# A change to a kernel

A Trainium2 kernel in raw Bass. Each change is traced through the code before it is run; then its result is given, and at the end why.

## The inputs

From the reference program:

~~~python
kernel_name = 'mk_vit_tower_cls_d1_tok_img1024_r4_01a92c'
~~~

The reference program's inputs, by name, type and shape:

~~~text
x: float32 [16, 96, 96, 3]
cls_tok: float32 [1, 1, 256]
L0_tok_W_proj: float32 [256, 768]
L0_tok_b_proj: float32 [256]
L0_tok_pos_emb: float32 [36, 256]
L0_attn_Wq: float32 [256, 256]
L0_attn_Wk: float32 [256, 256]
L0_attn_Wv: float32 [256, 256]
L0_attn_Wo: float32 [256, 256]
L0_attn_bo: float32 [256]
L0_attn_betas: float32 [1, 4, 1, 1]
L0_attn_mem: float32 [4, 64, 64]
L0_attn_z: float32 [4, 64, 1]
L0_ffn_ln_gamma: float32 [256]
L0_ffn_ln_beta: float32 [256]
L0_ffn_router_w: float32 [8, 256]
L0_ffn_w12: float32 [8, 2048, 256]
L0_ffn_w3: float32 [8, 256, 1024]
~~~

## The kernel

This version passes the check below. Parts that the changes do not touch are left out, as marked.

~~~python
from contextlib import ExitStack
import numpy as np
import concourse.bass as bass
from concourse import mybir
F32 = mybir.dt.float32
F32R = mybir.dt.float32r
BF16 = mybir.dt.bfloat16
U32 = mybir.dt.uint32
ALU = mybir.AluOpType
ACT = mybir.ActivationFunctionType
AX_X = mybir.AxisListType.X
P = 128
D = 256
KD = D // P
IMAGES, SIDE, PATCH, CHANNELS = 16, 96, 16, 3
NPATCH = (SIDE // PATCH) ** 2
S = NPATCH + 1
T = IMAGES * S
KE = PATCH * PATCH * CHANNELS // P
IMG_PER_GROUP = P // S
G_ROWS = IMG_PER_GROUP * S
GROUPS = -(-T // G_ROWS)
ROWS = [min(G_ROWS, T - g * G_ROWS) for g in range(GROUPS)]
HEADS, HD = 4, 64
HALF = T // 2
EXPERTS, TOPK = 8, 2
# ... lines 27 to 34 stand in the diff
EPS = 1e-5
# ... lines 36 to 71 stand in the diff
        def sb1(name, shape, dt=F32):
            return dense.enter_context(nc.sbuf_tensor(name, shape, dt))
        pos = sb1("pos", [G_ROWS, D])
        bias = sb1("bias", [G_ROWS, D])
        ident_bf = sb1("ident_bf", [G_ROWS, G_ROWS], BF16)
# ... lines 77 to 83 stand in the diff
        def in_x_space(rows, a, b, c):
            start = x_taken[0]
            x_taken[0] += a * b * c
            return x_flat[0:rows, start:start + a * b * c].rearrange("p (a b c) -> p a b c", a=a, b=b)
# ... lines 88 to 95 stand in the diff
        head_rows = sb1("head_rows", [2 * HEADS, 2, P])
        head_rows_r = sb1("head_rows_r", [2 * HEADS, 2, P], F32R)
        gate = sb1("gate", [G_ROWS, HEADS])
        keep = sb1("keep", [G_ROWS, HEADS])
        h = sb1("h", [G_ROWS, GROUPS, D])
        hn = sb1("hn", [G_ROWS, GROUPS, D])
# ... lines 102 to 117 left out
        den_split = sb1("den_split", [G_ROWS, GROUPS, 2, HEADS], F32R)
        denT = sb1("denT", [2 * HEADS, T], F32R)
        memgate = in_x_space(P, 1, 2, HALF)[:, 0]
        probs = in_x_space(G_ROWS, 2, HEADS, G_ROWS)
        probsT = in_x_space(G_ROWS, 2, HEADS, G_ROWS)
# ... lines 123 to 130 stand in the diff
        mv2 = sb1("mv2", [G_ROWS, GROUPS, 2])
        var1 = sb1("var1", [G_ROWS, GROUPS])
        var2 = sb1("var2", [G_ROWS, GROUPS])
        rstd1 = sb1("rstd1", [G_ROWS, GROUPS])
        rstd2 = sb1("rstd2", [G_ROWS, GROUPS])
# ... lines 136 to 148 stand in the diff
        in_ident = sem("in_ident")
        in_w = sem("in_w")
# ... lines 151 to 161 left out
        in_ffn = sem("in_ffn")
# ... lines 163 to 198 left out
        h2_done = sem("h2_done")
        h2_stored = sem("h2_stored")
# ... lines 201 to 226 stand in the diff
        hid_done = sem("hid_done")
        down_done = sem("down_done")
        yT_done = sem("yT_done")
        y_in_psum = sem("y_in_psum")
        yw_done = [sem(f"yw_done{s}") for s in range(2)]
        scattered = [[sem(f"scattered{b}_{s}") for s in range(2)] for b in range(2)]
        def cols(g):
            return slice(g * G_ROWS, g * G_ROWS + ROWS[g])
        WIDE = [(m, n) for m in range(2) for n in range(2)]
        def half(n):
            return slice(n * HALF, (n + 1) * HALF)
        S_BANK = ((0, 1), (2, 3))
# ... lines 239 to 245 stand in the diff
            for g in range(GROUPS):
                sp.dma_start(x_sb[:, g, :, :], xT[g]).then_inc(in_x[g], 16)
                if g == 0:
                    sp.dma_start(pos[:, :], pos_cls).then_inc(in_pos, 16)
                    sp.dma_start(bias[:, :], bias_rows).then_inc(in_pos, 16)
            sp.dma_start(mask[:, :], c_mask).then_inc(in_attn, 16)
            sp.dma_start(bo_b[:, :], bo.partition_broadcast(G_ROWS)).then_inc(in_attn, 16)
            sp.dma_start(gate[:, :], betas.partition_broadcast(G_ROWS)).then_inc(in_attn, 16)
# ... lines 254 to 274 stand in the diff
                sp.dma_start(w12[e % 3][:, :], w12T[e]).then_inc(w12_in[e % 3], 16)
                sp.wait_ge(down_done, FC * (e - 1))
                sp.dma_start(w3[e % 2][:, :, :], w3T[e]).then_inc(w3_in[e % 2], 16)
            for b in range(2):
                for s in range(2):
                    sp.wait_ge(scattered[b][s], 16 * EXPERTS // 2)
            sp.wait_ge(h2_stored, 16 * GROUPS)
        @block.tensor
        def _(pe):
            E_BANK, T_BANK, V_BANK = (0, 1), (2, 3), (4, 5)
            def embed(g):
# ... lines 286 to 291 left out
                for k in range(KE):
# ... lines 293 to 297 left out
                    mm = pe.matmul(o, x_lo[g % 2][:, k, :], wp_hi[:, k, :], start=False, stop=(k == KE - 1))
                mm.then_inc(embed_done, 1)
            def turn_hn(g):
# ... lines 301 to 306 left out
                for k in range(KD):
                    tr = pe.transpose(bank[T_BANK[g % 2]][:, k * P:k * P + R], hn[0:R, g, k * P:(k + 1) * P], ident[0:R, 0:R])
                tr.then_inc(hnT_in_psum, 1)
            def value(g):
# ... lines 311 to 319 left out
                for k in range(KD):
                    pe.matmul(o, hnT_hi[:, k, full], w_hi[:, 2, k, :], start=(k == 0), stop=False)
                    pe.matmul(o, hnT_hi[:, k, full], w_lo[:, 2, k, :], start=False, stop=False)
                    mm = pe.matmul(o, hnT_lo[:, k, full], w_hi[:, 2, k, :], start=False, stop=(k == KD - 1))
# ... lines 324 to 345 left out
            def memory_den():
                pe.wait_ge(v_done, GROUPS)
                for g in range(GROUPS):
                    R = ROWS[g]
                    for m in range(2):
                        if g == 0 or cols(g - 1).stop <= HALF < cols(g).stop:
                            pe.wait_ge(sq_done, (1 if g == 0 else 2) + 2 * m)
                        mm = pe.matmul(bank[4][0:R, g * HEADS:(g + 1) * HEADS], sqT[:, m, cols(g)], z_sb[:, m, :],
                                       start=(m == 0), stop=(m == 1))
                mm.then_inc(den_in_psum, 1)
            def memory_turn():
                pe.wait_ge(den_done, 1)
                for g in range(GROUPS):
                    R = ROWS[g]
                    b, c = g // (GROUPS // 2), g % (GROUPS // 2) * G_ROWS
                    tr = pe.transpose(bank[4 + b][0:2 * HEADS, c:c + R],
# ... lines 362 to 373 left out
            def score(g):
# ... lines 375 to 380 left out
                for hd in range(HEADS):
                    rows = slice(HD * (hd % 2), HD * (hd % 2) + HD)
                    mm = pe.matmul(bank[S_BANK[g % 2][hd % 2]][0:R, (hd // 2) * R:(hd // 2 + 1) * R], qT[rows, hd // 2, cols(g)],
                                   kT[rows, hd // 2, cols(g)], start=False, stop=True, skip_group_check=True)
                mm.then_inc(s_in_psum, 1)
            def turn_probs(g):
# ... lines 387 to 392 left out
                for hd in range(HEADS):
                    tr = pe.transpose(bank[PT_BANK][0:R, hd * R:(hd + 1) * R], probs[0:R, g % 2, hd, 0:R], ident[0:R, 0:R])
                tr.then_inc(pT_in_psum, 1)
            def attend(g):
# ... lines 397 to 400 left out
                for hd in range(HEADS):
                    rows = slice(HD * (hd % 2), HD * (hd % 2) + HD)
                    mm = pe.matmul(bank[PV_BANK][rows, (hd // 2) * R:(hd // 2 + 1) * R],
                                   v_sb[0:R, g, hd * HD:(hd + 1) * HD], probsT[0:R, g % 2, hd, 0:R], start=True, stop=True)
                mm.then_inc(pv_done, 1)
            def project(g):
# ... lines 407 to 410 left out
                for k in range(2):
                    mm = pe.matmul(bank[WO_BANK][0:R, 0:D], aoT[:, g % 2, k, 0:R], w_sb[:, 3, k, :],
                                   start=(k == 0), stop=(k == 1))
                mm.then_inc(wo_done, 1)
            def turn_xn(g):
# ... lines 416 to 424 stand in the diff
                pe.wait_ge(xnT_done, g + 1)
                for k in range(KD):
# ... lines 427 to 432 stand in the diff
            score(0)
            score(1)
# ... lines 435 to 481 stand in the diff
                for part in range(2):
                    o = bank[GU_BANK[step % len(GU_BANK)]][:, part * NS:(part + 1) * NS]
                    for k in range(KD):
                        mm = pe.matmul(o, w[:, part, k, :], xb[b][:, k, :], start=(k == 0), stop=(k == KD - 1))
                mm.then_inc(gate_up_in_psum, 1)
            def down(e, fc):
# ... lines 488 to 493 left out
                for k in range(KD):
                    mm = pe.matmul(bank[YT_BANK[k]][:, 0:NS], w3[e % 2][:, fc, k * P:(k + 1) * P], hid[:, step % 4, :],
                                   start=(fc == 0), stop=(fc == FC - 1))
                mm.then_inc(down_done, 1)
            def turn_y(e):
                pe.wait_ge(yT_done, KD * (e + 1))
                if e >= 1:
                    pe.wait_ge(yw_done[1], e)
                for s, n in enumerate(TILE_SLOTS):
# ... lines 503 to 516 stand in the diff
                        down(e - 1, FC - 2 + fc)
# ... lines 518 to 525 stand in the diff
        @block.scalar
        def _(act):
            act.dma_start(wp_sb[:, :, :], wpT).then_inc(in_embed, 16)
            act.dma_start(ident[:, :], c_ident).then_inc(in_ident, 16)
# ... lines 530 to 574 left out
            def softmax(t):
# ... lines 576 to 579 left out
                for hd in range(HEADS):
                    a = act.activation(probs[0:R, t % 2, hd, 0:R], bank[S_BANK[t % 2][hd % 2]][0:R, (hd // 2) * R:(hd // 2 + 1) * R], ACT.Exp,
                                       bias=negmax[0:R, t, hd:hd + 1], accum_out=psums[0:R, t, hd:hd + 1])
                a.then_inc(exp_done, 1)
            def copy_probsT(g):
                R = ROWS[g]
                act.wait_ge(pT_in_psum, g + 1)
                if g >= 2:
# ... lines 588 to 604 stand in the diff
            act.activation(denT[:, first:T], bank[5][0:2 * HEADS, 0:T - first], ACT.Copy).then_inc(denT_done, 1)
            softmax(0)
            for n in range(len(WIDE)):
                act.wait_ge(mem_in_psum, n + 1)
                if n >= 2:
# ... lines 610 to 627 stand in the diff
                if step >= 2:
                    act.wait_ge(hid_done, step - 1)
                act.activation(sg[:, step % 2, :], bank[GU_BANK[step % len(GU_BANK)]][:, 0:NS], ACT.Silu).then_inc(silu_done, 1)
            def take_yT(e):
                act.wait_ge(down_done, FC * (e + 1))
                if e >= 1:
                    act.wait_ge(y_in_psum, e)
                for k in range(KD):
# ... lines 636 to 655 stand in the diff
                        outputs(e - 1)
                    if e + 1 < EXPERTS and fc == 6:
# ... lines 658 to 661 left out
        def _(dve):
            steps = [0]
            def then(ins):
                steps[0] += 1
# ... lines 666 to 680 stand in the diff
                dve.tensor_scalar(hn[0:R, g, :], h[0:R, g, :], mv1[0:R, g, 0:1], rstd1[0:R, g:g + 1],
                                  ALU.subtract, ALU.mult).then_inc(hn_done, 1)
            def split_x(g):
                dve.wait_ge(x_hi_done, g + 1)
                dve.tensor_tensor(x_lo[g % 2], x_sb[:, g, :, :], x_hi[g % 2].bitcast(F32), ALU.subtract).then_inc(x_lo_done, 1)
# ... lines 686 to 697 left out
            for g in range(GROUPS):
# ... lines 699 to 706 left out
                dve.tensor_scalar(var1[0:R, g:g + 1], mv1[0:R, g, 1:2], EPS, None, ALU.add).then_inc(var1_done, 1)
# ... lines 708 to 711 left out
                norm1(g)
            split_hnT(GROUPS - 1)
# ... lines 714 to 719 stand in the diff
            then(dve.tensor_scalar(keep[:, :], gate[:, :], -1.0, 1.0, ALU.mult, ALU.add))
            for n, (m, hf) in enumerate(WIDE):
                dve.wait_ge(q_done, n + 1)
                dve.tensor_scalar(qneg[:, m, half(hf)], qT[:, m, half(hf)], 0.0, None, ALU.min).then_inc(qneg_done, 1)
            for n, (m, hf) in enumerate(WIDE):
                dve.wait_ge(qexp_done, n + 1)
                dve.scalar_tensor_tensor(out=sqT[:, m, half(hf)], in0=qT[:, m, half(hf)], scalar=0.0,
                                         in1=qneg[:, m, half(hf)], op0=ALU.max, op1=ALU.add).then_inc(sq_done, 1)
            def row_max(g):
# ... lines 729 to 749 left out
            def normalise(g):
# ... lines 751 to 756 left out
            def add_memory(g):
# ... lines 758 to 765 left out
            def residual(g):
# ... lines 767 to 769 left out
                dve.tensor_tensor(h2[0:R, g, :], bank[WO_BANK][0:R, 0:D], h[0:R, g, :], ALU.add).then_inc(h2_done, 1)
                dve.wait_ge(h2_done, g + 1)
                then(dve.bn_stats(stats[0:R, g, :], h2[0:R, g, :]))
                then(dve.bn_aggr(mv2[0:R, g, :], stats[0:R, g, :]))
# ... lines 774 to 860 stand in the diff
                if step >= 4:
                    dve.wait_ge(down_done, step - 3)
                dve.tensor_tensor(hid[:, step % 4, :], bank[GU_BANK[step % len(GU_BANK)]][:, NS:2 * NS], sg[:, step % 2, :],
                                  ALU.mult).then_inc(hid_done, 1)
# ... lines 865 to 880 stand in the diff
            pool.tensor_tensor(wp_lo[:, KE // 2:KE, :], wp_sb[:, KE // 2:KE, :], wp_hi[:, KE // 2:KE, :].bitcast(F32),
                               ALU.subtract).then_inc(wp_lo_done[1], 1)
            pool.wait_ge(in_pos, 32)
            pool.tensor_tensor(pos[:, :], pos[:, :], bias[:, :], ALU.add).then_inc(pos_done, 1)
            pool.wait_ge(consts_set, 1)
            for g in range(GROUPS):
                R = ROWS[g]
                if g < 3:
                    pool.wait_ge(w_hi_done, g + 1)
                    which = (2, 0, 1)[g]
                    pool.tensor_tensor(w_lo[:, which, :, :], w_sb[:, which, :, :], w_hi[:, which, :, :].bitcast(F32),
                                       ALU.subtract).then_inc(w_lo_done, 1)
# ... lines 893 to 895 left out
            for g in range(GROUPS):
# ... lines 897 to 917 stand in the diff
            for e in range(EXPERTS):
                if e >= 1:
                    for s in range(2):
                        pool.wait_ge(scattered[1 - e % 2][s], 16 * ((e - 1) // 2 + 1))
                for s in range(2):
                    scatter(e, s)
def _constants():
    q = np.arange(G_ROWS)
# ... lines 926 to 938 stand in the diff
    import concourse.bacc as bacc
    from concourse.bass_utils import run_bass_kernel_spmd
    side = SIDE // PATCH
    def to_partitions(a, k):
        return a.reshape(k, P, -1).transpose(1, 0, 2)
# ... lines 944 to 956 left out
    weights = [np.asarray(w).T for w in (L0_attn_Wq, L0_attn_Wk, L0_attn_Wv, L0_attn_Wo)]
    arrays = [
        tokens.transpose(0, 3, 2, 1),
        to_partitions(np.asarray(L0_tok_W_proj).T, KE),
        np.tile(image_rows, (IMG_PER_GROUP, 1)),
# ... lines 962 to 968 stand in the diff
    ] + _constants()
    nc = bacc.Bacc("TRN2", target_bir_lowering=False, num_devices=1)
    inputs, args = {}, []
    for n, a in enumerate(arrays):
        a = np.ascontiguousarray(a)
# ... lines 974 to 979 left out
~~~

## The check

Each version is built for the chip and then run in the instruction-level simulator with its race detector on. The run must end, and the outputs must be finite and agree with the reference within bounds. A version can fail by a data race, a semaphore race, a deadlock, NaN or inf, wrong values, a read of memory that it has not written, or a refusal by the build. The simulator fills memory that was never written with NaN and refuses most reads of bytes that still belong to an earlier tile.

## Change 1, to the kernel above

~~~diff
--- before.py
+++ after.py
@@ -27,8 +27,12 @@
 F = 1024
 FC = F // P
 CAP = -(-T * TOPK * 5 // (4 * EXPERTS))
-NS = CAP + CAP % 2
+NS = CAP
 TILE_SLOTS = (P, NS - P)
+LANES = (P, 48)
+ROW = 288
+TOP_AT, TOPI_AT, TOKEN_AT = D, D + 8, D + 16
+AREA = 640
 SCATTER_ROWS = (P, 64)
 PIECE = 2 * KD * P
 STEPS = EXPERTS * FC
@@ -36,36 +40,34 @@
 FAR = 4096.0
 MASKED = -3.0e38
 def vit_tower(nc, xT, wpT, pos_cls, bias_rows, wqkvoT, bo, betas, mem_diag, z4, gamma, beta, routerT, w12T, w3T,
-              c_mask, c_before, c_ident, c_slots, c_token, c_head, out):
+              c_mask, c_before, c_ident, c_token, c_head, c_expert, c_area, out):
     with ExitStack() as ctx:
         def sb(name, shape, dt=F32):
             return ctx.enter_context(nc.sbuf_tensor(name, shape, dt))
         def sem(name):
             return ctx.enter_context(nc.semaphore(name))
         bank = [ctx.enter_context(nc.psum_tensor(f"bank{i}", [P, 512], F32)) for i in range(8)]
-        slot_iota = sb("slot_iota", [G_ROWS, NS])
+        rows_dram = nc.dram_tensor("token_rows", (EXPERTS * AREA, ROW), F32, kind="Internal").ap()
         expert_iota = sb("expert_iota", [G_ROWS, EXPERTS])
-        token_info = sb("token_info", [G_ROWS, GROUPS])
+        expert_of = sb("expert_of", [P, EXPERTS])
         ident = sb("ident", [P, P])
         h2 = sb("h2", [P, GROUPS, D])
-        xn_hi = sb("xn_hi", [G_ROWS, GROUPS, D], F32R)
-        xn_lo = sb("xn_lo", [G_ROWS, GROUPS, D], F32R)
+        rowbuf = sb("rowbuf", [G_ROWS + 1, GROUPS, ROW])
+        rows_in = sb("rows_in", [P, EXPERTS, 2, ROW])
         logits = sb("logits", [G_ROWS, GROUPS, EXPERTS])
-        top = sb("top", [G_ROWS, GROUPS, 8])
-        top_i = sb("top_i", [G_ROWS, GROUPS, 8], U32)
-        top_f = sb("top_f", [G_ROWS, GROUPS, 8])
-        hot0 = sb("hot0", [G_ROWS, GROUPS, EXPERTS])
-        hot1 = sb("hot1", [G_ROWS, GROUPS, EXPERTS])
-        hot = sb("hot", [G_ROWS, GROUPS, EXPERTS])
-        place = sb("place", [G_ROWS, EXPERTS, GROUPS])
-        gap = sb("gap", [G_ROWS, GROUPS])
-        e1 = sb("e1", [G_ROWS, GROUPS])
-        unused = sb("unused", [G_ROWS, GROUPS])
-        p0 = sb("p0", [G_ROWS, GROUPS])
-        p1 = sb("p1", [G_ROWS, GROUPS])
-        wt = sb("wt", [G_ROWS, EXPERTS, GROUPS])
-        wt1 = sb("wt1", [G_ROWS, EXPERTS, GROUPS])
-        info = sb("info", [G_ROWS, EXPERTS, GROUPS, 4], F32R)
+        hots = sb("hots", [G_ROWS, 2, EXPERTS])
+        hot = sb("hot", [G_ROWS, GROUPS, EXPERTS], BF16)
+        placed = sb("placed", [G_ROWS, 2, EXPERTS])
+        dest = sb("dest", [G_ROWS + 1, GROUPS, 2], U32)
+        before_bf = sb("before_bf", [G_ROWS, G_ROWS], BF16)
+        ones_bf = sb("ones_bf", [G_ROWS, G_ROWS], BF16)
+        area_bf = sb("area_bf", [1, EXPERTS], BF16)
+        gamma_t = sb("gamma_t", [P, KD])
+        beta_t = sb("beta_t", [P, KD])
+        chosen = sb("chosen", [P, 2, EXPERTS, 2])
+        gap = sb("gap", [P, EXPERTS, 2])
+        e1 = sb("e1", [P, EXPERTS, 2])
+        unused = sb("unused", [1, 8])
         w12 = [sb(f"w12_{b}", [P, FC * PIECE]) for b in range(2)]
         w3 = [sb(f"w3_{b}", [P, FC, D]) for b in range(2)]
         dense = ExitStack()
@@ -77,7 +79,6 @@
         mask_bf = sb1("mask_bf", [G_ROWS, G_ROWS], BF16)
         mask = sb1("mask", [G_ROWS, G_ROWS])
         before = sb1("before", [G_ROWS, G_ROWS])
-        ones = sb1("ones", [G_ROWS, G_ROWS])
         x_flat = sb1("x_flat", [P, GROUPS * KE * G_ROWS])
         x_sb = x_flat[:, :].rearrange("p (g k c) -> p g k c", g=GROUPS, k=KE)
         x_taken = [0]
@@ -88,8 +89,7 @@
         wp_sb = sb1("wp_sb", [P, KE, D])
         w_sb = sb1("w_sb", [P, 4, KD, D])
         bo_b = sb1("bo_b", [G_ROWS, D])
-        gamma_b = sb1("gamma_b", [G_ROWS, D])
-        beta_b = sb1("beta_b", [G_ROWS, D])
+        area_row = sb1("area_row", [1, EXPERTS])
         router_sb = sb1("router_sb", [P, KD, EXPERTS])
         mem_bd = sb1("mem_bd", [P, 2, P])
         z_sb = sb1("z_sb", [P, 2, HEADS])
@@ -123,8 +123,6 @@
         negmax = sb1("negmax", [G_ROWS, GROUPS, HEADS])
         psums = sb1("psums", [G_ROWS, GROUPS, HEADS])
         aoT = in_x_space(P, 2, 2, G_ROWS)
-        xg = hn
-        xn = hn
         xnT = sb1("xnT", [P, 2, KD, G_ROWS])
         stats = sb1("stats", [G_ROWS, GROUPS, 6])
         mv1 = sb1("mv1", [G_ROWS, GROUPS, 2])
@@ -136,13 +134,12 @@
         minus_half = sb1("minus_half", [G_ROWS, 1])
         dense.close()
         w12.append(sb("w12_2", [P, FC * PIECE]))
-        pick = sb("pick", [G_ROWS, GROUPS, NS], F32R)
         xb = [sb(f"xb{b}", [P, KD, NS]) for b in range(2)]
         sg = sb("sg", [P, 2, NS])
         hid = sb("hid", [P, 4, NS])
         yT = sb("yT", [P, KD, NS])
-        w_slot = [sb(f"w_slot{b}", [P, 2]) for b in range(2)]
-        slot_token = [sb(f"slot_token{b}", [P, 2], U32) for b in range(2)]
+        w_slot = sb("w_slot", [P, EXPERTS, 2])
+        slot_token = sb("slot_token", [P, EXPERTS, 2], U32)
         yw = [[sb(f"yw{b}_{s}", [P, D]) for s in range(2)] for b in range(2)]
         in_embed = sem("in_embed")
         in_x = [sem(f"in_x{g}") for g in range(GROUPS)]
@@ -201,26 +198,27 @@
         var2_done = sem("var2_done")
         rstd2_done = sem("rstd2_done")
         xn_done = sem("xn_done")
-        xn_hi_done = sem("xn_hi_done")
-        xn_lo_done = sem("xn_lo_done")
         xnT_in_psum = sem("xnT_in_psum")
         xnT_done = sem("xnT_done")
         logits_in_psum = sem("logits_in_psum")
         logits_read = sem("logits_read")
         hot_done = sem("hot_done")
         count_done = sem("count_done")
-        place_done = sem("place_done")
+        dest_done = sem("dest_done")
+        rows_cleared = sem("rows_cleared")
+        area_cleared = sem("area_cleared")
+        rowbuf_set = sem("rowbuf_set")
+        in_token = sem("in_token")
+        rows_sent = sem("rows_sent")
+        rows_back = [sem(f"rows_back{e}") for e in range(EXPERTS)]
         gap_done = sem("gap_done")
         e1_done = sem("e1_done")
-        info_done = sem("info_done")
         dve_step = sem("dve_step")
         slots_cleared = sem("slots_cleared")
         w12_in = [sem(f"w12_in{b}") for b in range(3)]
         w3_in = [sem(f"w3_in{b}") for b in range(2)]
-        pick_done = sem("pick_done")
-        gather_done = sem("gather_done")
+        xT_in_psum = sem("xT_in_psum")
         xb_done = sem("xb_done")
-        slots_in_psum = sem("slots_in_psum")
         slots_done = sem("slots_done")
         gate_up_in_psum = sem("gate_up_in_psum")
         silu_done = sem("silu_done")
@@ -239,7 +237,6 @@
         PT_BANK = 4
         PV_BANK, WO_BANK = 5, 6
         ROUTER_BANK = 7
-        PLACE_BANK = 3
         block = ctx.enter_context(nc.Block())
         @block.sync
         def _(sp):
@@ -254,21 +251,31 @@
             sp.dma_start(z_sb[:, :, :], z4).then_inc(in_attn, 16)
             sp.dma_start(mem_bd[:, :, :], mem_diag).then_inc(in_attn, 16)
             sp.dma_start(head_rows[:, :, :], c_head).then_inc(in_attn, 16)
+            sp.dma_start(gamma_t[:, :], gamma).then_inc(in_ffn, 16)
+            sp.dma_start(beta_t[:, :], beta).then_inc(in_ffn, 16)
+            sp.dma_start(router_sb[:, :, :], routerT).then_inc(in_ffn, 16)
+            sp.dma_start(before[:, :], c_before).then_inc(in_ffn, 16)
+            sp.dma_start(expert_iota[:, :], c_expert.partition_broadcast(G_ROWS)).then_inc(in_ffn, 16)
+            sp.dma_start(expert_of[:, :], c_expert.partition_broadcast(P)).then_inc(in_ffn, 16)
+            sp.dma_start(area_row[:, :], c_area).then_inc(in_ffn, 16)
+            sp.wait_ge(rowbuf_set, 1)
+            sp.dma_start(rowbuf[0:G_ROWS, :, TOKEN_AT], c_token).then_inc(in_token, 16)
+            sp.wait_ge(rows_cleared, 1)
+            clear_rows = 12
+            sp.dma_start(rows_dram.rearrange("(e r) w -> e (r w)", e=EXPERTS)[:, 0:P // EXPERTS * clear_rows * ROW]
+                         .rearrange("e (q c) -> e q c", q=P // EXPERTS),
+                         rows_in[:, 0:clear_rows // 2, :, :].rearrange("p a s w -> p (a s w)")).then_inc(area_cleared, 16)
             for b in range(2):
                 sp.dma_start(w12[b][:, :], w12T[b]).then_inc(w12_in[b], 16)
                 sp.dma_start(w3[b][:, :, :], w3T[b]).then_inc(w3_in[b], 16)
-                if b == 0:
-                    sp.dma_start(gamma_b[:, :], gamma.partition_broadcast(G_ROWS)).then_inc(in_ffn, 16)
-                    sp.dma_start(beta_b[:, :], beta.partition_broadcast(G_ROWS)).then_inc(in_ffn, 16)
-                    sp.dma_start(router_sb[:, :, :], routerT).then_inc(in_ffn, 16)
-                    sp.dma_start(before[:, :], c_before).then_inc(in_ffn, 16)
-                    sp.dma_start(slot_iota[:, :], c_slots.partition_broadcast(G_ROWS)).then_inc(in_ffn, 16)
-                    sp.dma_start(expert_iota[:, :], c_slots[0:EXPERTS].partition_broadcast(G_ROWS)).then_inc(in_ffn, 16)
-                    sp.dma_start(token_info[:, :], c_token).then_inc(in_ffn, 16)
             for g in range(GROUPS):
                 sp.wait_ge(h2_done, g + 1)
                 sp.dma_start(out[g * G_ROWS:g * G_ROWS + ROWS[g], :], h2[0:ROWS[g], g, :]).then_inc(h2_stored, 16)
-            sp.wait_ge(place_done, 1)
+            sp.wait_ge(rows_sent, 16 * 2 * GROUPS)
+            for e in range(EXPERTS):
+                for lo, hi in ((0, P), (P, P + LANES[1]), (P + LANES[1], NS)):
+                    s, at = lo // P, lo % P
+                    sp.dma_start(rows_in[at:at + hi - lo, e, s, :], rows_dram[e * AREA + lo:e * AREA + hi, :]).then_inc(rows_back[e], 16)
             for e in range(2, EXPERTS):
                 if e >= 3:
                     sp.wait_ge(gate_up_in_psum, FC * (e - 2))
@@ -416,9 +423,9 @@
                 R = ROWS[g]
                 pe.wait_ge(xn_done, g + 1)
                 if g >= 1:
-                    pe.wait_ge(logits_read, g)
+                    pe.wait_ge(dest_done, g)
                 for k in range(KD):
-                    tr = pe.transpose(bank[ROUTER_BANK][:, k * P:k * P + R], xn[0:R, g, k * P:(k + 1) * P], ident[0:R, 0:R])
+                    tr = pe.transpose(bank[ROUTER_BANK][:, k * P:k * P + R], rowbuf[0:R, g, k * P:(k + 1) * P], ident[0:R, 0:R])
                 tr.then_inc(xnT_in_psum, 1)
             def route(g):
                 R = ROWS[g]
@@ -427,6 +434,15 @@
                     mm = pe.matmul(bank[ROUTER_BANK][0:R, 2 * P:2 * P + EXPERTS], xnT[:, g % 2, k, 0:R],
                                    router_sb[:, k, :], start=(k == 0), stop=(k == KD - 1))
                 mm.then_inc(logits_in_psum, 1)
+            def count(g):
+                R = ROWS[g]
+                o = bank[ROUTER_BANK][0:R, 2 * P + EXPERTS:2 * P + 2 * EXPERTS]
+                pe.wait_ge(logits_read, g + 1)
+                pe.matmul(o, ones_bf[0:1, 0:R], area_bf[:, :], start=True, stop=False)
+                for past in range(g):
+                    pe.matmul(o, ones_bf[:, 0:R], hot[:, past, :], start=False, stop=False)
+                pe.wait_ge(hot_done, g + 1)
+                pe.matmul(o, before_bf[0:R, 0:R], hot[0:R, g, :], start=False, stop=True).then_inc(count_done, 1)
             memory_den()
             pe.wait_ge(k_done, 4)
             pe.wait_ge(mask_set, 1)
@@ -435,47 +451,24 @@
             memory_turn()
             memory()
             for t in range(GROUPS + 7):
-                for lag, stage in ((6, route), (3, turn_probs), (4, project), (5, turn_xn), (0, score), (3, attend)):
+                for lag, stage in ((6, route), (3, turn_probs), (4, project), (6, count), (5, turn_xn), (0, score), (3, attend)):
                     if 0 <= t - lag < GROUPS and not (stage == score and t - lag < 2):
                         stage(t - lag)
-            pe.wait_ge(hot_done, 1)
-            for g in range(GROUPS - 1):
-                later = GROUPS - 1 - g
-                pe.matmul(bank[PLACE_BANK][0:G_ROWS, (g + 1) * EXPERTS:GROUPS * EXPERTS].rearrange("p (g e) -> p g e", e=EXPERTS),
-                          ones[:, :], hot[:, g:g + 1, :].broadcast_to([G_ROWS, later, EXPERTS]),
-                          start=(g == 0), stop=False, skip_group_check=True)
-            pe.wait_ge(hot_done, 2)
-            mm = pe.matmul(bank[PLACE_BANK][0:G_ROWS, 0:GROUPS * EXPERTS], before[:, :],
-                           hot[:, :, :].rearrange("p g e -> p (g e)"), start=False, stop=True, skip_group_check=True)
-            mm.then_inc(count_done, 1)
             GU_BANK, YT_BANK, XB_BANK, Y_BANK = (0, 1, 2, 7), (3, 4), 5, 6
-            def gather(e):
+            def turn_x(e):
+                pe.wait_ge(rows_back[e], 48)
                 if e >= 1:
-                    pe.wait_ge(slots_done, e)
+                    pe.wait_ge(xb_done, KD * e)
                 for k in range(KD):
-                    for part, x in enumerate((xn_hi, xn_lo)):
-                        for g in range(GROUPS):
-                            if k == 0 and part == 0 and g % (GROUPS // 2) == 0:
-                                pe.wait_ge(pick_done, 2 * e + 1 + g // (GROUPS // 2))
-                            R = ROWS[g]
-                            mm = pe.matmul(bank[XB_BANK][:, k * NS:(k + 1) * NS], x[0:R, g, k * P:(k + 1) * P], pick[0:R, g, :],
-                                           start=(part == 0 and g == 0), stop=(part == 1 and g == GROUPS - 1))
-                mm.then_inc(gather_done, 1)
-            def slot_info(e):
-                if e == 0:
-                    pe.wait_ge(info_done, 1)
-                    pe.wait_ge(xb_done, 1)
-                for s, n in enumerate(TILE_SLOTS):
-                    for g in range(GROUPS):
-                        R = ROWS[g]
-                        mm = pe.matmul(bank[XB_BANK][0:n, 2 * NS + 4 * s:2 * NS + 4 * s + 4], pick[0:R, g, s * P:s * P + n],
-                                       info[0:R, e, g, :], start=(g == 0), stop=(g == GROUPS - 1))
-                mm.then_inc(slots_in_psum, 1)
+                    for s, n in enumerate(TILE_SLOTS):
+                        tr = pe.transpose(bank[XB_BANK][:, k * D + s * P:k * D + s * P + n], rows_in[0:n, e, s, k * P:(k + 1) * P],
+                                          ident[0:n, 0:n])
+                tr.then_inc(xT_in_psum, 1)
             def gate_up(e, fc):
                 step, b = FC * e + fc, e % 2
                 if fc == 0:
                     pe.wait_ge(w12_in[e % 3], 16 * (e // 3) + 16)
-                    pe.wait_ge(xb_done, e + 1)
+                    pe.wait_ge(xb_done, KD * (e + 1))
                 if step >= len(GU_BANK):
                     pe.wait_ge(hid_done, step - len(GU_BANK) + 1)
                 w = w12[e % 3][:, fc * PIECE:(fc + 1) * PIECE].rearrange("p (n k f) -> p n k f", n=2, k=KD)
@@ -503,14 +496,10 @@
                     for k in range(KD):
                         tr = pe.transpose(bank[Y_BANK][0:n, s * D + k * P:s * D + (k + 1) * P], yT[:, k, s * P:s * P + n], ident[:, :])
                 tr.then_inc(y_in_psum, 1)
-            pe.wait_ge(xn_hi_done, GROUPS)
-            pe.wait_ge(xn_lo_done, GROUPS)
-            gather(0)
+            turn_x(0)
             for e in range(EXPERTS):
                 for fc in range(FC):
                     gate_up(e, fc)
-                    if e == 0 and fc == 0:
-                        slot_info(0)
                     if fc >= 2:
                         down(e, fc - 2)
                     elif e >= 1:
@@ -518,8 +507,7 @@
                     if e >= 1 and fc == 2:
                         turn_y(e - 1)
                     if fc == 5 and e + 1 < EXPERTS:
-                        gather(e + 1)
-                        slot_info(e + 1)
+                        turn_x(e + 1)
             down(EXPERTS - 1, FC - 2)
             down(EXPERTS - 1, FC - 1)
             turn_y(EXPERTS - 1)
@@ -588,17 +576,17 @@
                     act.wait_ge(pv_done, g - 1)
                 act.activation(probsT[0:R, g % 2, :, 0:R], bank[PT_BANK][0:R, 0:HEADS * R].rearrange("p (h c) -> p h c", h=HEADS),
                                ACT.Copy).then_inc(pT_done, 1)
-            def split_xn(g):
-                R = ROWS[g]
-                act.wait_ge(xn_done, g + 1)
-                act.activation(xn_hi[0:R, g, :], xn[0:R, g, :], ACT.Copy).then_inc(xn_hi_done, 1)
             def copy_xnT(g):
                 R = ROWS[g]
                 act.wait_ge(xnT_in_psum, g + 1)
                 if g >= 2:
                     act.wait_ge(logits_in_psum, g - 1)
-                act.activation(xnT[:, g % 2, :, 0:R], bank[ROUTER_BANK][:, 0:2 * P].rearrange("p (k c) -> p k c", k=KD)[:, :, 0:R],
-                               ACT.Copy).then_inc(xnT_done, 1)
+                if g == 0:
+                    act.wait_ge(in_ffn, 112)
+                for k in range(KD):
+                    a = act.activation(xnT[:, g % 2, k, 0:R], bank[ROUTER_BANK][:, k * P:k * P + R], ACT.Identity,
+                                       scale=gamma_t[:, k:k + 1], bias=beta_t[:, k:k + 1])
+                a.then_inc(xnT_done, 1)
             act.wait_ge(denT_in_psum, 1)
             first = GROUPS // 2 * G_ROWS
             act.activation(denT[:, 0:first], bank[4][0:2 * HEADS, 0:first], ACT.Copy).then_inc(denT_done, 1)
@@ -610,18 +598,18 @@
                     act.wait_ge(mem_done, n - 1)
                 act.activation(memgate[:, n % 2, :], bank[4 + n % 2][:, 0:HALF], ACT.Copy).then_inc(memgate_done, 1)
             for t in range(GROUPS + 7):
-                for lag, stage in ((6, split_xn), (1, softmax), (5, copy_xnT), (2, copy_probsT)):
+                for lag, stage in ((1, softmax), (5, copy_xnT), (2, copy_probsT)):
                     if 0 <= t - lag < GROUPS and not (stage == softmax and t - lag < 1):
                         stage(t - lag)
-            act.wait_ge(gap_done, 1)
-            act.activation(e1[:, :], gap[:, :], ACT.Exp).then_inc(e1_done, 1)
             GU_BANK, YT_BANK, XB_BANK, Y_BANK = (0, 1, 2, 7), (3, 4), 5, 6
             def take_tokens(e):
-                act.wait_ge(gather_done, e + 1)
-                if e >= 1:
-                    act.wait_ge(slots_in_psum, e + 1)
-                act.activation(xb[e % 2][:, :, :], bank[XB_BANK][:, 0:KD * NS].rearrange("p (k c) -> p k c", k=KD),
-                               ACT.Copy).then_inc(xb_done, 1)
+                act.wait_ge(xT_in_psum, e + 1)
+                for k in range(KD):
+                    act.activation(xb[e % 2][:, k, :], bank[XB_BANK][:, k * D:k * D + NS], ACT.Identity,
+                                   scale=gamma_t[:, k:k + 1], bias=beta_t[:, k:k + 1]).then_inc(xb_done, 1)
+            def weigh():
+                act.wait_ge(gap_done, 1)
+                act.activation(e1[:, :, :], gap[:, :, :], ACT.Exp).then_inc(e1_done, 1)
             def silu(e, fc):
                 step = FC * e + fc
                 act.wait_ge(gate_up_in_psum, step + 1)
@@ -636,20 +624,22 @@
                     act.activation(yT[:, k, :], bank[YT_BANK[k]][:, 0:NS], ACT.Copy).then_inc(yT_done, 1)
             def outputs(e):
                 b = e % 2
-                act.wait_ge(slots_done, e + 1)
                 act.wait_ge(y_in_psum, e + 1)
                 for s, n in enumerate(TILE_SLOTS):
                     if e == 0:
                         act.wait_ge(slots_cleared, 1)
+                        act.wait_ge(slots_done, 1)
                     if e >= 2:
                         act.wait_ge(scattered[b][s], 16 * (e // 2))
                     act.activation(yw[b][s][0:n, :], bank[Y_BANK][0:n, s * D:(s + 1) * D], ACT.Copy,
-                                   scale=w_slot[b][0:n, s:s + 1]).then_inc(yw_done[s], 1)
-            act.activation(unused[:, :], gap[:, :], ACT.Silu)
+                                   scale=w_slot[0:n, e, s:s + 1]).then_inc(yw_done[s], 1)
+            act.activation(unused[:, :], area_row[:, :], ACT.Silu)
             take_tokens(0)
             for e in range(EXPERTS):
                 for fc in range(FC):
                     silu(e, fc)
+                    if e == 0 and fc == 4:
+                        weigh()
                     if e >= 1 and fc == 1:
                         take_yT(e - 1)
                     if e >= 1 and fc == 3:
@@ -666,15 +656,15 @@
                 ins.then_inc(dve_step, 1)
                 dve.wait_ge(dve_step, steps[0])
             dve.memset(minus_half[:, :], -0.5).then_inc(consts_set, 1)
-            dve.memset(ones[:, :], 1.0)
+            dve.memset(ones_bf[:, :], 1.0)
+            dve.memset(dest[:, :, :], EXPERTS * AREA)
+            dve.memset(rowbuf[:, :, :], 0.0).then_inc(rowbuf_set, 1)
+            dve.memset(rows_in[:, :, :, :], 0.0).then_inc(rows_cleared, 1)
             dve.wait_ge(in_ident, 16)
             dve.tensor_copy(ident_bf[:, :], ident[0:G_ROWS, 0:G_ROWS])
             dve.memset(logits[:, :, :], 0.0)
-            dve.memset(top[:, :, :], 0.0)
-            dve.memset(top_i[:, :, :], 0)
             dve.memset(den[:, :, :], 1.0)
             dve.memset(hot[:, :, :], 0.0)
-            then(dve.memset(info[:, :, :, :].bitcast(F32), 0.0))
             def norm1(g):
                 R = ROWS[g]
                 dve.wait_ge(rstd1_done, g + 1)
@@ -714,6 +704,9 @@
             dve.wait_ge(in_attn, 96)
             dve.tensor_copy(head_rows_r[:, :, :], head_rows[:, :, :])
             dve.tensor_copy(mask_bf[:, :], mask[:, :]).then_inc(mask_set, 1)
+            dve.wait_ge(in_ffn, 112)
+            dve.tensor_copy(before_bf[:, :], before[:, :])
+            dve.tensor_copy(area_bf[:, :], area_row[:, :])
             dve.wait_ge(gate_exp, 1)
             then(dve.tensor_scalar(gate[:, :], gate[:, :], 1.0, None, ALU.add))
             then(dve.reciprocal(gate[:, :], gate[:, :]))
@@ -774,87 +767,57 @@
                 dve.tensor_scalar(var2[0:R, g:g + 1], mv2[0:R, g, 1:2], 1.0 + EPS, EPS * EPS, ALU.mult, ALU.add).then_inc(var2_done, 1)
             def norm2(g):
                 R = ROWS[g]
-                if g == 0:
-                    dve.wait_ge(in_ffn, 112)
-                then(dve.scalar_tensor_tensor(out=xg[0:R, g, :], in0=h2[0:R, g, :], scalar=mv2[0:R, g, 0:1],
-                                              in1=gamma_b[0:R, :], op0=ALU.subtract, op1=ALU.mult))
                 dve.wait_ge(rstd2_done, g + 1)
-                dve.scalar_tensor_tensor(out=xn[0:R, g, :], in0=xg[0:R, g, :], scalar=rstd2[0:R, g:g + 1],
-                                         in1=beta_b[0:R, :], op0=ALU.mult, op1=ALU.add).then_inc(xn_done, 1)
+                dve.tensor_scalar(rowbuf[0:R, g, 0:D], h2[0:R, g, :], mv2[0:R, g, 0:1], rstd2[0:R, g:g + 1],
+                                  ALU.subtract, ALU.mult).then_inc(xn_done, 1)
             def rank(g):
                 R = ROWS[g]
                 dve.wait_ge(logits_in_psum, g + 1)
                 dve.tensor_scalar(logits[0:R, g, :], bank[ROUTER_BANK][0:R, 2 * P:2 * P + EXPERTS], 1e4, -1e4,
                                   ALU.min, ALU.max).then_inc(logits_read, 1)
                 dve.wait_ge(logits_read, g + 1)
-                then(dve.max(top[0:R, g, :], logits[0:R, g, :]))
-                then(dve.max_index(top_i[0:R, g, :], top[0:R, g, :], logits[0:R, g, :]))
-            def choices(g0, g1):
-                R, gs = ROWS[g0], slice(g0, g1)
-                then(dve.tensor_copy(top_f[:, gs, :], top_i[:, gs, :]))
-                hots = expert_iota[:, :].unsqueeze(1).broadcast_to([G_ROWS, g1 - g0, EXPERTS])
-                dve.tensor_tensor(hot0[:, gs, :], hots, top_f[:, gs, 0:1].broadcast_to([G_ROWS, g1 - g0, EXPERTS]), ALU.is_equal)
-                then(dve.tensor_tensor(hot1[:, gs, :], hots, top_f[:, gs, 1:2].broadcast_to([G_ROWS, g1 - g0, EXPERTS]), ALU.is_equal))
-                dve.tensor_tensor(hot[0:R, gs, :], hot0[0:R, gs, :], hot1[0:R, gs, :], ALU.add).then_inc(hot_done, 1)
-            GU_BANK, XB_BANK = (0, 1, 2, 7), 5
-            def choose(e, part):
-                if e >= 1:
-                    dve.wait_ge(gather_done, e)
-                    dve.wait_ge(slots_in_psum, e)
-                gs = slice(part * (GROUPS // 2), (part + 1) * (GROUPS // 2))
-                dve.tensor_tensor(pick[:, gs, :], slot_iota[:, :].unsqueeze(1).broadcast_to([G_ROWS, GROUPS // 2, NS]),
-                                  place[:, e, gs].unsqueeze(2).broadcast_to([G_ROWS, GROUPS // 2, NS]), ALU.is_equal).then_inc(pick_done, 1)
+                top = rowbuf[0:R, g, TOP_AT:TOP_AT + 8]
+                top_i = rowbuf[0:R, g, TOPI_AT:TOPI_AT + 8].bitcast(U32)
+                then(dve.max(top, logits[0:R, g, :]))
+                then(dve.max_index(top_i, top, logits[0:R, g, :]))
+                then(dve.tensor_tensor(hots[0:R, :, :], expert_iota[0:R, :].unsqueeze(1).broadcast_to([R, 2, EXPERTS]),
+                                       top_i[:, 0:2].unsqueeze(2).broadcast_to([R, 2, EXPERTS]), ALU.is_equal))
+                dve.tensor_tensor(hot[0:R, g, :], hots[0:R, 0, :], hots[0:R, 1, :], ALU.add).then_inc(hot_done, 1)
+            def send(g):
+                R = ROWS[g]
+                dve.wait_ge(count_done, g + 1)
+                then(dve.tensor_tensor(placed[0:R, :, :], hots[0:R, :, :],
+                                       bank[ROUTER_BANK][0:R, 2 * P + EXPERTS:2 * P + 2 * EXPERTS].unsqueeze(1).broadcast_to([R, 2, EXPERTS]), ALU.mult))
+                dve.tensor_reduce(dest[0:R, g, :], placed[0:R, :, :], AX_X, ALU.add).then_inc(dest_done, 1)
+            GU_BANK = (0, 1, 2, 7)
             memory_den()
             row_max(0)
             row_max(1)
             for n, (m, hf) in enumerate(WIDE):
                 memory_part(n, m, hf)
             for t in range(GROUPS + 7):
-                for lag, stage in ((5, residual), (4, add_memory), (1, row_max), (6, rank), (5, norm2), (2, normalise)):
+                for lag, stage in ((5, residual), (4, add_memory), (1, row_max), (6, rank), (5, norm2), (6, send), (2, normalise)):
                     if 0 <= t - lag < GROUPS and not (stage == row_max and t - lag < 2):
                         stage(t - lag)
-                if t == GROUPS + 4:
-                    choices(0, GROUPS - 1)
-            choices(GROUPS - 1, GROUPS)
-            dve.wait_ge(count_done, 1)
-            place_gp = place[:, :, :].rearrange("p e g -> p g e")
-            then(dve.scalar_tensor_tensor(out=place_gp, in0=bank[PLACE_BANK][0:G_ROWS, 0:GROUPS * EXPERTS].rearrange("p (g e) -> p g e", e=EXPERTS),
-                                          scalar=1.0, in1=hot[:, :, :], op0=ALU.add, op1=ALU.mult))
-            dve.tensor_scalar(place[:, :, :], place[:, :, :], -1.0, None, ALU.add).then_inc(place_done, 1)
-            dve.wait_ge(place_done, 1)
-            dve.wait_ge(xn_lo_done, GROUPS)
-            choose(0, 0)
-            choose(0, 1)
-            dve.tensor_tensor(gap[:, :], top[:, :, 1], top[:, :, 0], ALU.subtract).then_inc(gap_done, 1)
-            dve.wait_ge(e1_done, 1)
-            then(dve.tensor_scalar(p0[:, :], e1[:, :], 1.0, 1e-12, ALU.add, ALU.add))
-            then(dve.reciprocal(p0[:, :], p0[:, :]))
-            then(dve.tensor_tensor(p1[:, :], p0[:, :], e1[:, :], ALU.mult))
-            wt_gp = wt[:, :, :].rearrange("p e g -> p g e")
-            wt1_gp = wt1[:, :, :].rearrange("p e g -> p g e")
-            dve.tensor_tensor(wt_gp, hot0[:, :, :], p0[:, :].unsqueeze(2).broadcast_to([G_ROWS, GROUPS, EXPERTS]), ALU.mult)
-            then(dve.tensor_tensor(wt1_gp, hot1[:, :, :], p1[:, :].unsqueeze(2).broadcast_to([G_ROWS, GROUPS, EXPERTS]), ALU.mult))
-            then(dve.tensor_tensor(wt[:, :, :], wt[:, :, :], wt1[:, :, :], ALU.add))
-            dve.tensor_copy(info[:, :, :, 0], token_info[:, :].unsqueeze(1).broadcast_to([G_ROWS, EXPERTS, GROUPS]))
-            then(dve.tensor_copy(info[:, :, :, 1], wt[:, :, :]))
-            dve.tensor_tensor(info[:, :, :, 2], wt[:, :, :], info[:, :, :, 1].bitcast(F32), ALU.subtract).then_inc(info_done, 1)
             for b in range(2):
                 for s in range(2):
                     clear_ins = dve.memset(yw[b][s][:, :], 0.0)
-                then(dve.memset(slot_token[b][:, :], int(FAR)))
             clear_ins.then_inc(slots_cleared, 1)
-            def slots(e):
-                b = e % 2
-                dve.wait_ge(slots_in_psum, e + 1)
-                dve.wait_ge(xb_done, e + 1)
-                if e >= 2:
-                    for s in range(2):
-                        dve.wait_ge(scattered[b][s], 16 * (e // 2))
-                for s, n in enumerate(TILE_SLOTS):
-                    raw = bank[XB_BANK][0:n, 2 * NS + 4 * s:2 * NS + 4 * s + 4]
-                    dve.tensor_reduce(w_slot[b][0:n, s:s + 1], raw[:, 1:3], AX_X, ALU.add)
-                    last = dve.tensor_scalar(slot_token[b][0:n, s:s + 1], raw[:, 0:1], FAR, None, ALU.add)
-                last.then_inc(slots_done, 1)
+            def slots_before():
+                for e in range(EXPERTS):
+                    dve.wait_ge(rows_back[e], 48)
+                for k in range(2):
+                    dve.tensor_tensor(chosen[:, k, :, :], rows_in[:, :, :, TOPI_AT + k].bitcast(U32),
+                                      expert_of[:, :].unsqueeze(2).broadcast_to([P, EXPERTS, 2]), ALU.is_equal)
+                dve.tensor_scalar(slot_token[:, :, :], rows_in[:, :, :, TOKEN_AT], FAR, None, ALU.add)
+                dve.tensor_tensor(gap[:, :, :], rows_in[:, :, :, TOP_AT + 1], rows_in[:, :, :, TOP_AT], ALU.subtract).then_inc(gap_done, 1)
+            def slots_after():
+                dve.wait_ge(e1_done, 1)
+                then(dve.tensor_tensor(chosen[:, 1, :, :], chosen[:, 1, :, :], e1[:, :, :], ALU.mult))
+                dve.tensor_scalar(e1[:, :, :], e1[:, :, :], 1.0, 1e-12, ALU.add, ALU.add)
+                then(dve.tensor_tensor(w_slot[:, :, :], chosen[:, 0, :, :], chosen[:, 1, :, :], ALU.add))
+                then(dve.reciprocal(e1[:, :, :], e1[:, :, :]))
+                dve.tensor_tensor(w_slot[:, :, :], w_slot[:, :, :], e1[:, :, :], ALU.mult).then_inc(slots_done, 1)
             def hidden(e, fc):
                 step = FC * e + fc
                 dve.wait_ge(silu_done, step + 1)
@@ -865,16 +828,10 @@
             for e in range(EXPERTS):
                 for fc in range(FC):
                     hidden(e, fc)
-                    if e == 0 and fc == 0:
-                        slots(0)
-                    if e + 1 < EXPERTS:
-                        if e == 0 and fc in (1, 2):
-                            choose(1, fc - 1)
-                        if fc == 6:
-                            slots(e + 1)
-                        if e + 2 < EXPERTS and fc == 7:
-                            choose(e + 2, 0)
-                            choose(e + 2, 1)
+                    if e == 0 and fc == 3:
+                        slots_before()
+                    if e == 0 and fc == 5:
+                        slots_after()
         @block.gpsimd
         def _(pool):
             pool.wait_ge(wp_hi_done, 2)
@@ -897,21 +854,29 @@
                 R = ROWS[g]
                 pool.wait_ge(hn_done, g + 1)
                 pool.tensor_tensor(h[0:R, g, :], h[0:R, g, :], bo_b[0:R, :], ALU.add).then_inc(h_bo_done, 1)
-            def split_xn(g):
-                R = ROWS[g]
-                pool.wait_ge(xn_hi_done, g + 1)
-                pool.tensor_tensor(xn_lo[0:R, g, :], xn[0:R, g, :], xn_hi[0:R, g, :].bitcast(F32), ALU.subtract).then_inc(xn_lo_done, 1)
+            def send(g):
+                n = -(-ROWS[g] // 16) * 16
+                pool.wait_ge(dest_done, g + 1)
+                if g == 0:
+                    pool.wait_ge(area_cleared, 16)
+                    pool.wait_ge(in_token, 16)
+                for k in range(TOPK):
+                    pool.indirect_dma_start(out=rows_dram, out_offset=bass.IndirectOffsetOnAxis(ap=dest[0:n, g, k:k + 1], axis=0),
+                                            in_=rowbuf[0:n, g, :], in_offset=None, bounds_check=EXPERTS * AREA - 1,
+                                            oob_is_err=False).then_inc(rows_sent, 16)
             for t in range(GROUPS + 1):
                 if t < GROUPS:
                     R = ROWS[t]
                     pool.wait_ge(var2_done, t + 1)
                     pool.tensor_tensor(rstd2[0:R, t:t + 1], var2[0:R, t:t + 1], minus_half[0:R, :], ALU.pow).then_inc(rstd2_done, 1)
                 if t >= 1:
-                    split_xn(t - 1)
+                    send(t - 1)
             def scatter(e, s):
                 b, n = e % 2, SCATTER_ROWS[s]
                 pool.wait_ge(yw_done[s], e + 1)
-                pool.indirect_dma_start(out=out, out_offset=bass.IndirectOffsetOnAxis(ap=slot_token[b][0:n, s:s + 1], axis=0),
+                if e == 0:
+                    pool.wait_ge(slots_done, 1)
+                pool.indirect_dma_start(out=out, out_offset=bass.IndirectOffsetOnAxis(ap=slot_token[0:n, e, s:s + 1], axis=0),
                                         in_=yw[b][s][0:n, :], in_offset=None, bounds_check=T - 1, oob_is_err=False,
                                         compute_op=ALU.add).then_inc(scattered[b][s], 16)
             pool.wait_ge(h2_stored, 16 * GROUPS)
@@ -926,13 +891,12 @@
     seen = (q[:, None] // S == q[None, :] // S) & (q[:, None] >= q[None, :])
     mask = np.where(seen, 0, MASKED).astype(np.float32)
     before = (q[:, None] < q[None, :]).astype(np.float32)
-    slots = np.arange(NS, dtype=np.float32)
-    slots[CAP:] = -2 - np.arange(NS - CAP)
+    expert = np.arange(EXPERTS, dtype=np.float32)
     token = (np.minimum(q[:, None] + G_ROWS * np.arange(GROUPS)[None, :], T) - FAR).astype(np.float32)
     head = np.zeros((2, HEADS, 2, P), np.float32)
     for n in range(HEADS):
         head[:, n, n // 2, n % 2 * HD:(n % 2 + 1) * HD] = 1
-    return [mask, before, np.eye(P, dtype=np.float32), slots, token, head.reshape(2 * HEADS, 2, P)]
+    return [mask, before, np.eye(P, dtype=np.float32), token, head.reshape(2 * HEADS, 2, P), expert, AREA * expert[None, :]]
 def kernel(x, cls_tok, L0_tok_W_proj, L0_tok_b_proj, L0_tok_pos_emb, L0_attn_Wq, L0_attn_Wk, L0_attn_Wv, L0_attn_Wo,
            L0_attn_bo, L0_attn_betas, L0_attn_mem, L0_attn_z, L0_ffn_ln_gamma, L0_ffn_ln_beta, L0_ffn_router_w,
            L0_ffn_w12, L0_ffn_w3):
@@ -962,7 +926,7 @@
         np.tile(bias_rows, (IMG_PER_GROUP, 1)),
         np.stack([to_partitions(w, KD) for w in weights], axis=1),
         np.asarray(L0_attn_bo), np.asarray(L0_attn_betas).reshape(HEADS), mem_diag, z4,
-        np.asarray(L0_ffn_ln_gamma), np.asarray(L0_ffn_ln_beta),
+        np.asarray(L0_ffn_ln_gamma).reshape(KD, P).T, np.asarray(L0_ffn_ln_beta).reshape(KD, P).T,
         to_partitions(np.asarray(L0_ffn_router_w).T, KD),
         np.asarray(L0_ffn_w12).reshape(EXPERTS, 2, FC, P, KD, P).transpose(0, 5, 2, 1, 4, 3).reshape(EXPERTS, P, -1),
         np.asarray(L0_ffn_w3).transpose(0, 2, 1).reshape(EXPERTS, FC, P, D).transpose(0, 2, 1, 3),
~~~

### Trace

1. Hunks in order.
 - Constants: `NS = CAP`; adds LANES, ROW, TOP_AT, TOPI_AT, TOKEN_AT, AREA.
 - Allocation: DRAM `rows_dram`, SBUF `rowbuf`, `rows_in`, `dest`, `hots`, `placed` and bf16 tables added. `xn_hi`, `xn_lo`, `pick`, `info`, `wt` and others removed. `w_slot` and `slot_token` become whole-expert tables.
 - Semaphores: `dest_done`, `rows_cleared`, `area_cleared`, `rowbuf_set`, `in_token`, `rows_sent`, `rows_back`, `xT_in_psum` added; `place_done`, `pick_done`, `gather_done`, `info_done` and others removed.
 - SP: early constants, token DMA, DRAM clear, row read-back.
 - PE: `turn_xn` reads `rowbuf`; `count` (bank 7) and `turn_x` (bank 5) added.
 - ACT: gamma and beta as scale and bias, `weigh`, `outputs`.
 - DVE: memsets, `norm2`, `rank`, `send`, `slots_before`, `slots_after`.
 - Pool: twelve indirect DMAs; `split_xn` gone.
 - Host: constants and gamma/beta layout.

2. Numbers. S=37, T=592, G_ROWS=111, GROUPS=6, ROWS=[111×5, 37]. CAP=ceil(5920/32)=185, so NS is 185 and TILE_SLOTS=(128, 57). Does an odd NS hurt? The fp32r operand `pick` is gone; `xb`, `w12`, `hid` are F32. Two halves take 370 of 512 columns in a bank. `turn_x` writes at `k * D + s * P`, ending at 256+128+57=441. This closes.

3. Constant loads. Seven DMAs increment `in_ffn` (gamma_t, beta_t, router, before, expert_iota, expert_of, area_row): 112, matching both waits. Could SP and DVE block each other? DVE's `rowbuf_set` and `rows_cleared` memsets come before any DVE wait, so SP passes and no cycle forms.

4. DRAM clear. `(e r) w -> e (r w)` gives [8, 184320]. The slice is 16·12·288=55296 elements, or 192 rows per expert. The source is 128 × (6·2·288=3456). Both sides hold 442368 elements, ordered e, q, c against p=16e+q. The destination shape is [8,16,3456] and the source [128,3456]; counts agree, but whether the builder wants equal shapes is not shown, and the Trainium skill does not say. Rows 0..191 cover every read of 0..184, so no unwritten DRAM is read.

5. Token DMA. `rowbuf[0:G_ROWS, :, TOKEN_AT]` is [111,6] with a 288-element step. The Trainium skill's DMA page says a strided last dim lowers to one descriptor per element: slow, but 666 elements are far below its limit. SP waits for `rowbuf_set` first, and DVE later writes only columns 0..271, so bytes are disjoint.

6. Routing. `top` is columns 256..263, `top_i` 264..271, token 272. `count(g)`: area base 640·e is 5·128·e, exact in bf16 up to 4480. Then past groups through `ones_bf`, then `before_bf` for the current group. `hot` is zeroed beforehand, and the matmuls of `count` read no unused rows: past groups are full and the current one is cut to `0:R`. `dest` = 640e + exclusive rank. Ranks stay below 592 < 640, so areas do not collide, and rows at rank 185 or more are never read back, as the capacity requires.

 Does the open accumulation group get disturbed? PE waits for `hot_done` inside it but issues nothing else, so no other start flag reaches bank 7.

7. Is a bf16 or U32 destination refused? `hot` holds 0 or 1 from an elementwise add. `dve.tensor_reduce(dest[0:R, g, :], ...)` sums eight fp32 values, only one nonzero, into U32. DVE computes in fp32 and values are below 2^24. A builder check aimed at narrow accumulators might object to a non-float output; the type is four bytes wide, and no printed line decides it. This is a residual risk.

8. Pipeline order at t=6. PE: `route(0)`, ..., `count(0)`, `turn_xn(1)`. DVE: `residual(1)`, ..., `rank(0)`, `norm2(1)`, `send(0)`. `route(0)` needs ACT's copy from t=5. `rank(0)` then gives `logits_read` and `hot_done`, `count(0)` gives `count_done`, `send(0)` gives `dest_done` 1, and `turn_xn(1)` waits for exactly that. Pool must give rstd2[1] before `norm2(1)`: its iteration 1 has rstd2(1) before `send(0)`. At t=7, rstd2(2) follows Pool's `send(0)`, already released. The last round, t=11, has `count(5)` and `send(5)` likewise. No cycle.

9. Bank 7. ACT's read precedes `route` by `xnT_done`; `rank`'s read precedes `count` by `logits_read`; `send`'s read precedes the next `turn_xn` by `dest_done`. `gate_up` reaches bank 7 only after `xb_done`, behind `rows_back`, behind all sends. No collision.

10. Indirect DMAs. n is 112 for full groups and 48 for the last; padding rows of `dest` hold 5120 by memset, above bound 5119, so they drop. `rowbuf` and `dest` have 112 partitions, so n fits. Destinations are distinct rows, so concurrent writes do not overlap. Pool waits for `area_cleared` and `in_token`. SP waits for 16·2·6=192, all increments of `rows_sent`, so no partial count is mistaken.

11. Read-back. Three DMAs per expert (128, 48 and 9 rows) give 48, as waited. The memset leaves partitions 57..127 of tile 1 at zero. Is the clear DMA's read of `rows_in` finished before these writes? `rows_sent` follows `area_cleared`, so yes. Empty slots have token 0, becoming 4096, above T-1, hence dropped, including partitions 57..63 of the 64-row scatter.

12. Weights. `slots_before` after hidden(0,3), `weigh` after silu(0,4), `slots_after` after hidden(0,5): silu(0,5) waits behind `weigh`, whose `gap_done` is already reachable. chosen0+chosen1·e1 over 1+e1 is right. In-place `e1` follows a `then` on its reader, and the reciprocal follows another. ACT and Pool wait for `slots_done` before `w_slot` and `slot_token`.

13. Overlay of `dense`. After close, tensors take 16384+2·1480+1480+2960+1480+64+64+4096=29488 bytes. `area_row`, read late by `act.activation(unused[:, :], area_row[:, :], ACT.Silu)`, lies after pos..before (about 3380), x_flat 15984, wp_sb 6144, w_sb 8192 and bo_b 1024: about 34.7 KB. It is not overwritten. The yw buffers cover only the raw Wq/Wk part of `w_sb`, long consumed. The w12_2 load follows `rows_sent`, so it is later than `project`.

14. Space. `rows_in` (18432) and `rowbuf` (6912) replace about 15 KB; peak growth is near 8 KB. Left-out allocations prevent the total, so this stays open.

15. `xb` reuse: `take_tokens(e+1)` follows silu(e,6), after gate_up of e-1; `turn_x` waits for `xb_done` KD·e. Values and gamma layout `reshape(KD, P).T` match.

16. Weighing. No race, deadlock or wrong value was found. What remains is build acceptance of the U32 reduce, the unequal DMA shapes and SBUF room. The riskiest access is the read of `rows_dram`, closed by `sp.wait_ge(rows_sent, 16 * 2 * GROUPS)`. The forecast is a pass, with a build refusal as the main alternative.

Verdict before the run: it passes the check (chance of passing: 66 in 100).

### Result

The version was refused by the build.

~~~text
ValueError: Your last dimension for rowbuf ap.ap=[[1728, 111], [288, 6]] isn't contiguous! This results in O(n) DMAs for 1 element each. Fix or silence with `dma_start(..., allow_slow_non_contiguous=True)` or `with nc.allow_non_contiguous_dma(reason=...)`, which add [1, 1] padding
  line 941, in kernel: vit_tower(nc, *args)
  line 241, in vit_tower: @block.sync
  line 262, in _: sp.dma_start(rowbuf[0:G_ROWS, :, TOKEN_AT], c_token).then_inc(in_token, 16)
~~~

## Trying a fix

The message refuses the destination of `sp.dma_start(rowbuf[0:G_ROWS, :, TOKEN_AT], c_token)` at line 262. `rowbuf` has GROUPS * ROW = 6 * 288 = 1728 elements per partition, so fixing the last index leaves 111 partitions of step 1728 and six elements of step 288. The last dimension is not contiguous, and each of the 666 tokens would be a one-element transfer. Change 1 set this off by putting the token number inside each row; before it, `c_token` went to the compact `token_info`. Unless it silences the check, a repair of this DMA has to supply a contiguous destination and still fill column 272 after the memset. A compact tile and a DVE copy do that without silencing the check. No other printed plain DMA has a strided last dimension.

~~~diff
--- before.py
+++ after.py
@@ -51,4 +51,5 @@
         expert_iota = sb("expert_iota", [G_ROWS, EXPERTS])
         expert_of = sb("expert_of", [P, EXPERTS])
+        token_info = sb("token_info", [G_ROWS, GROUPS])
         ident = sb("ident", [P, P])
         h2 = sb("h2", [P, GROUPS, D])
@@ -259,6 +260,5 @@
             sp.dma_start(expert_of[:, :], c_expert.partition_broadcast(P)).then_inc(in_ffn, 16)
             sp.dma_start(area_row[:, :], c_area).then_inc(in_ffn, 16)
-            sp.wait_ge(rowbuf_set, 1)
-            sp.dma_start(rowbuf[0:G_ROWS, :, TOKEN_AT], c_token).then_inc(in_token, 16)
+            sp.dma_start(token_info[:, :], c_token).then_inc(in_token, 16)
             sp.wait_ge(rows_cleared, 1)
             clear_rows = 12
@@ -706,4 +706,7 @@
             dve.tensor_copy(mask_bf[:, :], mask[:, :]).then_inc(mask_set, 1)
             dve.wait_ge(in_ffn, 112)
+            dve.wait_ge(rowbuf_set, 1)
+            dve.wait_ge(in_token, 16)
+            then(dve.tensor_copy(rowbuf[0:G_ROWS, :, TOKEN_AT], token_info[:, :]))
             dve.tensor_copy(before_bf[:, :], before[:, :])
             dve.tensor_copy(area_bf[:, :], area_row[:, :])
~~~

The DMA now fills six adjacent words per partition. DVE writes the strided column after `rowbuf_set` and `in_token`, and waits for that copy before any `dest_done` that releases Pool. The token load depends on no engine, so no cycle is added. The new tile costs 24 bytes per partition before padding. The first fault may have hidden others: the clear DMA's unequal shapes at the next lines, the U32 reduce, and the SBUF total remain unproved. Chance of passing: 62 in 100.

The patched version was refused by the build.

~~~text
ValueError: Not accumulating in float32! This might be a precision bug. Fix or silence `with nc.allow_low_precision(reason=...):`
  line 944, in kernel: vit_tower(nc, *args)
  line 651, in vit_tower: @block.vector
  line 804, in _: stage(t - lag)
  line 794, in send: dve.tensor_reduce(dest[0:R, g, :], placed[0:R, :, :], AX_X, ALU.add).then_inc(dest_done, 1)
~~~

### A second try, on top of the first

The run shows the first fault gone: SP's block was built, and the DVE block now stops at line 794, a second fault that the first one hid. `send` sums `placed[0:R, :, :]` over eight experts straight into `dest[0:R, g, :]`, which change 1 declares U32 because the indirect DMA takes offsets from it. The builder demands a float32 accumulation output here, unless `nc.allow_low_precision` silences the check. Step 7 left this very refusal open. At most one product of each eight is nonzero, so the fp32 sum is exact: below 8 * AREA = 5120. This repair supplies an F32 target for the sum and a separate conversion to U32, with `dest_done` moved to the conversion, since Pool and PE wait for it. The other changed reduction outputs are matmuls into F32 banks, and `hot` is an elementwise add.

~~~diff
--- before.py
+++ after.py
@@ -61,4 +61,5 @@
         placed = sb("placed", [G_ROWS, 2, EXPERTS])
         dest = sb("dest", [G_ROWS + 1, GROUPS, 2], U32)
+        dest_f = sb("dest_f", [G_ROWS, 2])
         before_bf = sb("before_bf", [G_ROWS, G_ROWS], BF16)
         ones_bf = sb("ones_bf", [G_ROWS, G_ROWS], BF16)
@@ -792,5 +793,6 @@
                 then(dve.tensor_tensor(placed[0:R, :, :], hots[0:R, :, :],
                                        bank[ROUTER_BANK][0:R, 2 * P + EXPERTS:2 * P + 2 * EXPERTS].unsqueeze(1).broadcast_to([R, 2, EXPERTS]), ALU.mult))
-                dve.tensor_reduce(dest[0:R, g, :], placed[0:R, :, :], AX_X, ALU.add).then_inc(dest_done, 1)
+                then(dve.tensor_reduce(dest_f[0:R, :], placed[0:R, :, :], AX_X, ALU.add))
+                dve.tensor_copy(dest[0:R, g, :], dest_f[0:R, :]).then_inc(dest_done, 1)
             GU_BANK = (0, 1, 2, 7)
             memory_den()
~~~

The sum now lands in F32, `then` orders it before the copy, and the copy writes exact integers below 5120 before `dest_done`. Memset rows of `dest` keep 5120. `dest_f` adds eight bytes per partition before padding, and its reuse by the next group comes behind the wait in `then` on the next write of `placed`. SP's clear with unequal shapes got past its call. The rest of DVE, Pool's indirect DMAs, the memory overlay and the races have not yet been exercised. Chance of passing: 70 in 100.

The patched version passed the check.

The run confirms that the build accepts both repairs, along with the unequal clear shapes and the SBUF total, and that the simulated run meets the check; the patched version was not run on a chip. The patch cures both faults. It gives up only the direct writes, adding two small tiles, one DVE copy of the token column and one small DVE copy per group. Pool's `pool.wait_ge(in_token, 16)` is now redundant behind `dest_done`. Neither repair was tested alone against races or values: the first alone was refused by the build, and the second was built only on top of it.

## Why change 1 failed

Two build rules decide the case, each taken from its message: in raw Bass a plain DMA may not have a strided last dimension, and a `tensor_reduce` with add needs a float32 output, unless the kernel explicitly permits otherwise. The Trainium skill's page on DMA gives the cost behind the first: one descriptor per element.

Before the change, the token load filled a whole tensor. The `tensor_reduce` in `slots` wrote F32 `w_slot`, and U32 `slot_token` came from an elementwise `tensor_scalar`.

On a chip. The build refuses this version, so no program exists and nothing reaches a chip.

The trace in hindsight. Step 5 went wrong. It wrote down the exact pattern, "[111,6] with a 288-element step", cited the page's warning, and closed with "slow, but 666 elements are far below its limit". It tested only the descriptor count and assumed that slow meant accepted. The earlier whole-tensor load was printed too, and the move from it to one column should have left refusal open. Step 16 then dropped this DMA from its list of build risks.

Step 7 holds: it left the U32 reduce as a risk, and the second run showed the refusal.

The other two worries fell away: the patched version keeps the DRAM clear of step 4 unchanged, and it fits with `token_info` and `dest_f` added to the space of step 14.

Step 13 has a small slip. By its own sums the `yw` buffers start at 29488 - 4096 = 25392, and `w_sb` starts at 3380 + 15984 + 6144 = 25508, so the first 116 bytes lie on the end of `wp_sb` and not on Wq. The slip is harmless: the patched version keeps these tensors in the same order and passed.

To carry over. When a change points a plain DMA at one column of a wider tensor, check the step of the access pattern's last dimension. A step other than 1 can be a build refusal as well as a cost, so a small element count does not close the question. Check also the output type of every accumulating reduction: exact values do not make an integer output acceptable to the build.
